# A change to a kernel

A Trainium2 kernel in raw Bass. Each change is traced through the code before it is run; then its result is given, and at the end why.

## The inputs

From the reference program:

~~~python
kernel_name = 'mk_conv_attn_hybrid_d4_conv_nchw512_r2_e3ce12'
~~~

The reference program's inputs, by name, type and shape:

~~~text
x: float32 [4, 256, 32, 32]
L0_conv_g_w: float32 [1, 256]
L0_conv_g_b: float32 [1]
L0_conv_theta_w: float32 [1, 256]
L0_conv_theta_b: float32 [1]
L0_conv_phi_w: float32 [1, 256]
L0_conv_phi_b: float32 [1]
L0_conv_w_w: float32 [256, 1]
L0_conv_w_b: float32 [256]
L0_conv_bn_gamma: float32 [256]
L0_conv_bn_beta: float32 [256]
L0_conv_bn_mean: float32 [256]
L0_conv_bn_var: float32 [256]
L0_conv_fc1_w: float32 [32, 256]
L0_conv_fc2_w: float32 [256, 32]
L1_conv_Wq: float32 [256, 256]
L1_conv_Wkv: float32 [512, 256]
L1_conv_Wo: float32 [256, 256]
L1_conv_bo: float32 [256]
L2_attn_ip_w: float32 [256, 256]
L2_attn_ip_b: float32 [256]
L2_attn_fw_ln_g: float32 [2, 256]
L2_attn_fw_ln_b: float32 [2, 256]
L2_attn_fw_slow_w: float32 [2, 776, 256]
L2_attn_fw_out_w: float32 [2, 256, 256]
L2_attn_ff_ln_g: float32 [256]
L2_attn_ff_ln_b: float32 [256]
L2_attn_ff_w1: float32 [1024, 256]
L2_attn_ff_b1: float32 [1024]
L2_attn_ff_w2: float32 [256, 1024]
L2_attn_ff_b2: float32 [256]
L2_ffn_input_patterns: float32 [1024, 256]
L2_ffn_process_input_weights: float32 [512, 1024]
L2_ffn_process_values: float32 [512, 128]
L2_ffn_output_input_weights: float32 [1024, 128]
L2_ffn_output_patterns: float32 [1024, 256]
L3_attn_w_qkv: float32 [256, 768]
L3_attn_conv_w: float32 [8, 8]
L3_attn_conv_b: float32 [8]
L3_attn_bn_gamma: float32 [8]
L3_attn_bn_beta: float32 [8]
L3_attn_w_out: float32 [256, 256]
L3_attn_b_out: float32 [256]
L3_ffn_w1: float32 [8, 256, 512]
L3_ffn_b1: float32 [8, 512]
L3_ffn_w2: float32 [8, 512, 256]
L3_ffn_b2: float32 [8, 256]
L3_ffn_wg: float32 [256, 8]
L3_ffn_bg: float32 [8]
~~~

## The kernel

This version passes the check below. Parts that the changes do not touch are left out, as marked.

~~~python
from contextlib import ExitStack
import concourse.bass as bass
from concourse import mybir
ALU = mybir.AluOpType
ACT = mybir.ActivationFunctionType
AX = mybir.AxisListType
F32 = mybir.dt.float32
P = 128
B, C, HW = 4, 256, 1024
T = B * HW
CH = C // P
GROUP = 512
NG = T // GROUP
TILE = 128
NT = T // TILE
HEADS, DH = 8, 32
# ... lines 17 to 22 left out
class Steps:
    def __init__(self, eng, sem):
        self.eng, self.sem, self.n = eng, sem, 0
    def clear(self):
        self.eng.sem_clear(self.sem)
        self.n = 0
    def mark(self, ins):
        ins.then_inc(self.sem, 1)
        self.n += 1
    def sync(self):
        self.eng.wait_ge(self.sem, self.n)
    def done(self, ins):
        ins.then_inc(self.sem, 1)
        self.n += 1
        self.eng.wait_ge(self.sem, self.n)
# ... lines 38 to 45 left out
        self.X = self.sb("X", [P, CH, T])
# ... lines 47 to 50 left out
        self.psum = ctx.enter_context(nc.psum_tensor("psum", [P, 8, 512], F32))
        self.bank = [self.psum[:, i, :] for i in range(8)]
    def sb(self, name, shape, ctx=None):
        return (ctx or self.ctx).enter_context(self.nc.sbuf_tensor(name, shape, F32))
# ... lines 55 to 58 left out
    def credit(eng, sem, n):
        eng.sem_inc(sem, n)
# ... lines 61 to 64 left out
    def const(self, name, lo=0, hi=P):
        return self.K[lo:hi, CONST[name], :]
# ... lines 67 to 86 left out
    nc, d, X = k.nc, k.d, k.X
# ... lines 88 to 90 left out
        sb = lambda n, s: k.sb(n, s, ctx)
# ... lines 92 to 107 left out
        st = sb("c_st", [P, CH, 2, 6])
# ... lines 109 to 119 left out
        s_w, s_map, s_th, s_pool, s_fc1, s_hid, s_fc2, s_exp, s_gst, s_gavg, s_gvar, s_gsd, s_pg, s_img = (
            k.sem("s_c_" + n) for n in "w map th pool fc1 hid fc2 exp gst gavg gvar gsd pg img".split())
        s_var, s_std, s_vps, s_vm, s_ops, s_om, s_dch = (
            k.sem("s_c_" + n) for n in "var std vps vm ops om dch".split())
        bank = k.bank
# ... lines 125 to 273 left out
def norm_stage(k, name, src, dst, gain=None, shift=None):
# ... lines 275 to 277 left out
        sq = k.sb(f"{name}_sq", [P, 2, CH, GROUP], ctx)
        var = k.sb(f"{name}_var", [P, 2, GROUP], ctx)
        rstd = k.sb(f"{name}_rstd", [P, 2, GROUP], ctx)
        s_mean, s_cen, s_sq, s_msq, s_var, s_std, s_dch = (
            k.sem(f"s_{name}_{n}") for n in "mean cen sq msq var std dch".split())
        bank = k.bank
# ... lines 284 to 345 left out
def dense_stage(k, name, w_dram, src, dst, bias=None, add=False):
# ... lines 347 to 349 left out
        s_w, s_mm, s_out = (k.sem(f"s_{name}_{n}") for n in "w mm out".split())
        bank = k.bank
# ... lines 352 to 384 left out
def ffn_stage(k, H, Y):
# ... lines 386 to 388 left out
    with ExitStack() as ctx:
# ... lines 390 to 393 left out
        s_w, s_up, s_relu, s_down, s_out = (k.sem(f"s_ff_{n}") for n in "w up relu down out".split())
        bank = k.bank
        with nc.Block() as block:
# ... lines 397 to 422 left out
            def _(act):
                act.wait_ge(s_w, 48)
                with act.Fori(0, NG // 2) as i:
                    for u in range(2):
                        for f in range(FT):
                            act.wait_ge(s_up, i * 2 * FT + u * FT + f + 1)
                            act.activation(hid[:, u, f, :], bank[f % 4][:, :], ACT.Relu,
                                           bias=b1[:, f:f + 1]).then_inc(s_relu, 1)
# ... lines 431 to 442 left out
def fast_weight_stage(k, layer, H):
# ... lines 444 to 446 left out
    QKN = 2 * C
    with ExitStack() as ctx:
        sb = lambda n, s: k.sb(f"{n_}_{n}", s, ctx)
# ... lines 450 to 465 left out
        keep = sb("keep", [P, NT])
# ... lines 467 to 472 left out
        bank = k.bank
# ... lines 474 to 477 left out
        rows = lambda c: slice(32 * c, 32 * c + 32)
        with nc.Block() as block:
# ... lines 480 to 488 left out
            def _(pe):
                def project(i):
                    pe.wait_ge(s_staged, i + 1)
                    for b, (lo, hi) in ((0, (0, QKN)), (3, (QKN, 3 * C + HEADS))):
                        for h in range(CH):
                            mm = pe.matmul(bank[b][:, 0:hi - lo], stage[:, h, :], w[:, h, lo:hi],
                                           start=(h == 0), stop=(h == CH - 1))
                    mm.then_inc(s_proj, 1)
                def turn(i, u):
                    pe.wait_ge(s_qk, i + 1)
                    for c in range(4):
                        pe.transpose(bank[2][:, P * c:P * c + P], qk[:, u, P * c:P * c + P], k.const("ident"))
                    for c in range(2):
                        mm = pe.transpose(bank[5][:, P * c:P * c + P], rhs[:, 1, P * c:P * c + P],
                                          k.const("ident"))
                    mm.then_inc(s_tr, 1)
# ... lines 505 to 528 left out
                def propagate(i, it):
                    for g in range(2):
# ... lines 531 to 535 left out
                        src = (rk if it else r0)[g]
# ... lines 537 to 638 left out
            def _(act):
                def exponentials(i):
                    act.wait_ge(s_dif, i + 1)
                    act.activation(ex[:, :], dif[:, :], ACT.Exp)
                    act.activation(eb[:, 0, :], bank[3][:, C:C + HEADS], ACT.Exp, scale=-1.0).then_inc(s_exp, 1)
                def turned(i, u):
                    act.wait_ge(s_tr, i + 1)
                    def split(per_head, src):
                        for j in range(HG):
                            last = act.activation(per_head[rows(j), :, j, :],
                                                  src[rows(j), :].rearrange("p (g t) -> p g t", g=2), ACT.Copy)
                        last.then_inc(s_trc, 1)
                    kt, bt, qt = bank[2][:, C:QKN], bank[5][:, 0:C], bank[2][:, 0:C]
# ... lines 652 to 683 left out
            def _(dve):
# ... lines 685 to 704 left out
                def masked(i, g):
                    dve.wait_ge(s_gram, i * 2 + g + 1)
                    L, Lt = (grid(bk(g)[:, :]) for bk in (BL, BT))
                    own.mark(dve.tensor_tensor(l8t[g][:, :, :], Lt, over("m8t"), ALU.mult))
                    own.mark(dve.tensor_tensor(l8[g][:, :, :], L, over("m8"), ALU.mult))
                    own.done(dve.tensor_tensor(loff[g][:, :, :], L, over("moff"), ALU.mult))
                    dve.tensor_tensor(z1[g][:, :, :], over("ident"), l8t[g][:, :, :],
                                      ALU.subtract).then_inc(s_l8, 1)
# ... lines 713 to 840 left out
def pattern_stage(k, H, unsure):
    nc, d = k.nc, k.d
    FAR = 2.0 ** 100
    N_IN, N_PROC, N_OUT, D_PV = 1024, 512, 1024, 128
    IN, PROC, OUT = (N_IN, 128, 4, 0), (N_PROC, 64, 4, 1), (N_OUT, 128, 5, 2)
    with ExitStack() as ctx:
        sb = lambda n, s: k.sb(f"pt_{n}", s, ctx)
# ... lines 848 to 869 left out
        bank, psum = k.bank, k.psum
        flat = lambda ap: ap.rearrange("p b n -> p (b n)")
        NR = NT // 4
        X, Y = 0, 2
# ... lines 874 to 877 left out
        with nc.Block() as block:
# ... lines 879 to 920 left out
            def _(pe):
# ... lines 922 to 929 left out
                def turn(v, u, job):
                    pe.wait_ge(s_k, job + 1)
                    pe.wait_ge(s_tc, job + 1)
                    for c in range(N_IN // P):
                        mm = pe.transpose(bank[2 + c // 4][:, P * (c % 4):P * (c % 4) + P],
                                          kept[:, v + u, P * c:P * c + P], k.const("ident"))
                    mm.then_inc(s_t, 1)
                    pe.wait_ge(s_tc, job + 2)
# ... lines 938 to 992 left out
            def _(act):
                def gelu(v, u, n, src, ready, at, sig):
                    act.wait_ge(ready, at)
                    act.activation(acts[:, v + u, 0:n], src, ACT.Gelu,
                                   accum_out=total[:, v + u:v + u + 1]).then_inc(sig, 1)
# ... lines 998 to 1006 left out
                def after_process(i, v, last):
                    for u in range(2):
                        act.wait_ge(s_top, 4 * i + v + u + 1)
                        act.activation(ex[:, u, :], acts[:, v + u, 0:N_PROC], ACT.Exp,
                                       bias=top[:, u:u + 1]).then_inc(s_ex, 1)
# ... lines 1012 to 1046 left out
            def _(dve):
# ... lines 1048 to 1052 left out
                def kth_largest(v, layer):
                    n, keep, counts, row = layer
# ... lines 1055 to 1095 left out
                    both(lambda u: dve.scalar_tensor_tensor(pick[:, u, :], num[:, 0, :], near[:, u, 0:1],
                                                            best[:, u, :], ALU.is_equal, ALU.mult,
                                                            accum_out=kth[:, u, 1:2]))
# ... lines 1099 to 1101 left out
                    both(lambda u: dve.scalar_tensor_tensor(eq7[:, u, :], num[:, 1, 0:7], near[:, u, 1:2],
                                                            eq7[:, u, :], ALU.is_equal, ALU.mult,
                                                            accum_out=sg[:, u, 4:5]))
# ... lines 1105 to 1114 left out
                def process(i, v):
                    for u in range(2):
                        dve.wait_ge(s_gp, 4 * i + v + u + 2)
                        dve.tensor_reduce(top[:, u:u + 1], acts[:, v + u, 0:N_PROC], AX.X, ALU.max,
                                          negate=True).then_inc(s_top, 1)
# ... lines 1120 to 1124 left out
                    both(lambda u: dve.scalar_tensor_tensor(side[:, u, 0:N_PROC], over[:, u, 0:N_PROC], 1.0,
                                                            ex[:, u, :], ALU.mult, ALU.mult,
                                                            accum_out=tot[:, u, 0:1]))
# ... lines 1128 to 1132 left out
                def round_(i, last=False):
# ... lines 1134 to 1144 left out
                    dve.wait_ge(s_k, 8 * i + (10 if not last else 8))
# ... lines 1146 to 1151 left out
                dve.wait_ge(s_k, 2)
# ... lines 1153 to 1159 left out
def unsure_stage(k, unsure, flag):
    nc = k.nc
    s_sum, s_flag = k.sem("s_us_sum"), k.sem("s_us_flag")
    with nc.Block() as block:
        @block.tensor
        def _(pe):
# ... lines 1166 to 1168 left out
            mm.then_inc(s_sum, 1)
        @block.vector
        def _(dve):
            dve.wait_ge(s_sum, 1)
# ... lines 1173 to 1175 left out
def search_stage(k, H):
    nc, d = k.nc, k.d
    TAKEN = -(2.0 ** 100)
    N_IN, N_PROC, N_OUT, D_PV = 1024, 512, 1024, 128
    K_IN, K_PROC, K_OUT = 128, 64, 128
    with ExitStack() as ctx:
        sb = lambda n, s: k.sb(f"ps_{n}", s, ctx)
# ... lines 1183 to 1191 left out
        ex = sb("ex", [P, N_PROC]); tot = sb("tot", [P, 2])
        agg = sb("agg", [P, TILE])
        (s_w, s_staged, s_a, s_g, s_k, s_t, s_tc, s_p, s_gp, s_top, s_ex, s_kp, s_tp, s_tpc, s_ag, s_agc,
         s_o, s_go, s_ko, s_to, s_toc, s_y, s_x, s_dch) = (k.sem(f"s_ps_{n}") for n in (
             "w staged a g k t tc p gp top ex kp tp tpc ag agc o go ko to toc y x dch").split())
        bank, psum = k.bank, k.psum
        with nc.Block() as block:
            @block.sync
            def _(sp):
                for to, n in ((w_in, "pt_in"), (w_proc, "pt_proc"), (w_val, "pt_val"), (w_out, "pt_out")):
                    sp.dma_start(to[:, :, :], d[n]).then_inc(s_w, 16)
                sp.dma_start(w_oi[:, :], d["pt_oi"]).then_inc(s_w, 16)
            @block.gpsimd
            def _(pool):
                with pool.Fori(0, NT) as i:
                    pool.wait_ge(s_a, i + 1)
                    pool.tensor_copy(stage[:, :, :], H[:, :, bass.ds(i * TILE, TILE)]).then_inc(s_staged, 1)
            @block.tensor
            def _(pe):
                pe.wait_ge(s_w, 80)
                k.credit(pe, s_a, 1)
                with pe.Fori(0, NT) as i:
# ... lines 1214 to 1219 left out
                    mm.then_inc(s_a, 1)
                    pe.wait_ge(s_k, i + 1)
# ... lines 1222 to 1224 left out
                    mm.then_inc(s_t, 1)
# ... lines 1226 to 1255 left out
            def _(act):
                flat = lambda ap: ap.rearrange("p b n -> p (b n)")
                k.credit(act, s_go, 1)
                with act.Fori(0, NT) as i:
                    act.wait_ge(s_a, i + 2)
                    act.activation(acts[:, :], flat(psum[:, 0:2, :]), ACT.Gelu).then_inc(s_g, 1)
                    act.wait_ge(s_t, i + 1)
                    act.activation(flat(keptT[:, :, :]), flat(psum[:, 2:4, :]), ACT.Copy).then_inc(s_tc, 1)
# ... lines 1264 to 1266 left out
                    act.activation(ex[:, :], acts[:, 0:N_PROC], ACT.Exp, bias=top[:, 0:1]).then_inc(s_ex, 1)
                    act.wait_ge(s_tp, i + 1)
                    act.activation(flat(keptT[:, 0:4, :]), bank[5], ACT.Copy).then_inc(s_tpc, 1)
                    act.wait_ge(s_ag, i + 1)
                    act.activation(agg[:, :], bank[6][:, 0:TILE], ACT.Copy).then_inc(s_agc, 1)
                    act.wait_ge(s_o, i + 1)
                    act.activation(acts[:, :], flat(psum[:, 0:2, :]), ACT.Gelu).then_inc(s_go, 1)
                    act.wait_ge(s_to, i + 1)
                    act.activation(flat(keptT[:, :, :]), flat(psum[:, 2:4, :]), ACT.Copy).then_inc(s_toc, 1)
            @block.vector
            def _(dve):
                own = Steps(dve, s_dch)
                def take(n, count, first=None):
                    own.done(dve.memset(best[:, :], 0.0))
                    for r in range(count // 8):
                        src = (left if r else acts)[:, 0:n]
# ... lines 1283 to 1286 left out
                with dve.Fori(0, NT) as i:
# ... lines 1288 to 1290 left out
                    dve.scalar_tensor_tensor(kept[:, :], left[:, :], TAKEN, acts[:, :], ALU.is_equal,
                                             ALU.mult).then_inc(s_k, 1)
# ... lines 1293 to 1295 left out
                    dve.wait_ge(s_ex, i + 1)
# ... lines 1297 to 1299 left out
                    dve.tensor_scalar(kept[:, 0:N_PROC], kept[:, 0:N_PROC], tot[:, 1:2], None,
                                      ALU.mult).then_inc(s_kp, 1)
                    dve.wait_ge(s_go, i + 2)
                    take(N_OUT, K_OUT)
                    dve.scalar_tensor_tensor(kept[:, :], left[:, :], TAKEN, acts[:, :], ALU.is_equal,
                                             ALU.mult).then_inc(s_ko, 1)
                    dve.wait_ge(s_y, i + 1)
                    dve.tensor_copy(H[:, :, bass.ds(i * TILE, TILE)],
                                    bank[7][:, 0:CH * TILE].rearrange("p (h t) -> p h t", h=CH)).then_inc(s_x, 1)
                dve.wait_ge(s_x, NT)
@stage
def head_mixing_stage(k, H):
    nc, d = k.nc, k.d
    QT_, QB = 16, 128
# ... lines 1314 to 1351 stand in the diff
                sp.dma_start(qmask[:, :, :], d["hm_qmask"]).then_inc(s_w, 16)
                sp.dma_start(cbcol[:, :], d["hm_cbcol"]).then_inc(s_w, 16)
# ... lines 1354 to 1439 stand in the diff
                                    g = 4 * o + j
# ... lines 1441 to 1559 stand in the diff
                cb = k.V[:, VEC["conv_b"], :]
                own.done(dve.tensor_scalar(st[:, 6, :], bank[1][:, 0:CH], 1.0 / (float(B) * HW * HW), None, ALU.mult))
                own.done(dve.tensor_tensor(st[:, 6, :], st[:, 6, :], cb, ALU.subtract))
                own.done(dve.scalar_tensor_tensor(st[:, 2, :], st[:, 1, :], -2.0, st[:, 6, :], ALU.mult, ALU.add))
                own.done(dve.tensor_tensor(st[:, 2, :], st[:, 2, :], st[:, 6, :], ALU.mult))
                own.done(dve.tensor_tensor(st[:, 2, :], st[:, 2, :], st[:, 0, :], ALU.add))
                dve.tensor_scalar(st[:, 3, :], st[:, 2, :], EPS, None, ALU.add).then_inc(s_var, 1)
                dve.wait_ge(s_sd, 1)
                own.done(dve.reciprocal(st[:, 5, :], st[:, 4, :]))
                own.done(dve.tensor_tensor(st[:, 5, :], st[:, 5, :], k.V[:, VEC["bn3_gamma"], :], ALU.mult))
                own.done(dve.scalar_tensor_tensor(st[:, 6, :], st[:, 6, :], -1.0, st[:, 5, :], ALU.mult, ALU.mult))
                own.done(dve.tensor_tensor(st[:, 6, :], st[:, 6, :], k.V[:, VEC["bn3_beta"], :], ALU.add))
                for h in range(CH):
                    own.done(dve.tensor_scalar(toff[:, h, :], vsum[:, :, h], st[:, 6, h:h + 1], None, ALU.mult))
# ... lines 1574 to 1579 left out
def expert_stage(k, H):
    nc, d, X = k.nc, k.d, k.X
    E, F = 8, 512
    FT = F // P
    with ExitStack() as ctx:
        sb = lambda n, s: k.sb(f"ex_{n}", s, ctx)
# ... lines 1586 to 1588 left out
        one = sb("one", [E, E, P])
# ... lines 1590 to 1595 left out
        (s_w, s_staged, s_lg, s_lgc, s_sub, s_exp, s_gate, s_gt, s_gtc, s_bc, s_up, s_relu, s_hid, s_down, s_out,
         s_dch) = (k.sem(f"s_ex_{n}") for n in names)
        bank = k.bank
        with nc.Block() as block:
            @block.sync
            def _(sp):
                for to, n in ((wg[:, :, :], "ex_wg"), (bg[:, :], "ex_bg"), (one[:, :, :], "ex_one"),
                              (b2[:, :], "ex_b2"), (b1[:, :, :], "ex_b1"), (w1[:, :, :, :], "ex_w1"),
                              (w2[:, :, :, :], "ex_w2")):
                    sp.dma_start(to, d[n]).then_inc(s_w, 16)
            @block.gpsimd
            def _(pool):
                with pool.Fori(0, NT) as i:
                    pool.wait_ge(s_lg, i + 1)
                    pool.tensor_copy(stage[:, :, :], H[:, :, bass.ds(i * TILE, TILE)]).then_inc(s_staged, 1)
# ... lines 1611 to 1661 left out
            def _(act):
# ... lines 1663 to 1665 left out
                act.activation(ge[:, :, :], cmp_[:, :, :], ACT.Exp).then_inc(s_exp, 1)
                for c in range(NT // 4):
                    act.wait_ge(s_gt, c + 1)
                    act.activation(gT[:, GROUP * c:GROUP * c + GROUP], bank[c % 4][0:E, :], ACT.Copy).then_inc(s_gtc, 1)
                with act.Fori(0, NG) as g:
                    for e in range(E):
                        for f in range(FT):
# ... lines 1673 to 1675 left out
                            act.activation(r[:, e % 2, f, :], bank[f], ACT.Relu,
                                           bias=b1[:, e, f:f + 1]).then_inc(s_relu, 1)
# ... lines 1678 to 1724 left out
def pattern_layer(k, H):
    with ExitStack() as ctx:
        unsure = k.sb("unsure", [P, 2], ctx)
        flag = ctx.enter_context(k.nc.sbuf_tensor("flag", [1, 1], mybir.dt.int32))
# ... lines 1729 to 1731 left out
        rows = k.nc.values_load(flag[:, :], min_val=0, max_val=2 ** 20)
# ... lines 1733 to 1738 left out
def store_stage(k, out, src=None):
    nc = k.nc
    s = k.sem("s_stored")
    src = k.X if src is None else src
    with nc.Block() as block:
        @block.sync
        def _(sp):
            for h in range(CH):
                sp.dma_start(out[:, P * h:P * h + P, :].rearrange("b p n -> p b n"),
                             src[:, h, :].rearrange("p (b n) -> p b n", b=B)).then_inc(s, 16)
            sp.wait_ge(s, 16 * CH)
def program(nc, d, out):
    with ExitStack() as ctx:
# ... lines 1752 to 1754 left out
        H = k.sb("H", [P, CH, T])
# ... lines 1756 to 1779 left out
    return np.ascontiguousarray(np.stack([m[n].astype(np.float32) for n in CONST], 1))
def layout(inputs):
# ... lines 1782 to 1784 left out
    rows = lambda w: w.reshape(w.shape[0] // P, P, w.shape[1]).transpose(1, 0, 2)
# ... lines 1786 to 1812 left out
        out[f"slow{n}"] = rows(np.concatenate(cols, 0).T)
        out[f"fo{n}"] = rows(a["L2_attn_fw_out_w"][n].T)
    out["ff_w1"] = rows(a["L2_attn_ff_w1"].T)
    out["ff_w2"] = rows(a["L2_attn_ff_w2"].T)
    start = np.zeros((3, 2, 6), np.float32)
    for row, (n, slope) in enumerate(((1024, 2.884), (512, 2.884), (1024, 3.3))):
        width = 400 / (0.3989 * 0.206 * n)
        start[row, 0] = np.array([slope, 0, slope - width, 0, slope + width, 0]) / n
        start[row, 1] = [0, 0, 0, 400, 0, -400]
    out["pt_start"] = np.repeat(start[None], P, 0)
    num = np.stack([np.arange(8), np.arange(1, 9), np.array([1, -1, 0, 0, 0, 0, 0, 0])])
    out["pt_num"] = np.repeat(num[None].astype(np.float32), P, 0)
    out["pt_in"] = rows(a["L2_ffn_input_patterns"].T)
    out["pt_proc"] = rows(a["L2_ffn_process_input_weights"].T)
# ... lines 1827 to 1836 stand in the diff
    out["hm_out"] = rows(a["L3_attn_w_out"])
    out["ex_w1"] = a["L3_ffn_w1"].reshape(8, CH, P, 512).transpose(2, 0, 1, 3)
    out["ex_w2"] = a["L3_ffn_w2"].reshape(8, 4, P, C).transpose(2, 0, 1, 3)
    out["ex_b1"] = a["L3_ffn_b1"].reshape(8, 4, P).transpose(2, 0, 1)
    out["ex_b2"] = a["L3_ffn_b2"]
    out["ex_wg"] = rows(a["L3_ffn_wg"])
    out["ex_bg"] = np.repeat(a["L3_ffn_bg"][None], P, 0)
    out["ex_one"] = np.repeat(np.eye(8, dtype=np.float32)[:, :, None], P, 2)
    out["ff_b1"] = a["L2_attn_ff_b1"].reshape(-1, P).T
    return {n: np.ascontiguousarray(w) for n, w in out.items()}
def kernel(**inputs):
    import concourse.bacc as bacc
    from concourse.bass_utils import run_bass_kernel_spmd
# ... lines 1850 to 1858 left out
~~~

## The check

Each version is built for the chip and then run in the instruction-level simulator with its race detector on. The run must end, and the outputs must be finite and agree with the reference within bounds. A version can fail by a data race, a semaphore race, a deadlock, NaN or inf, wrong values, a read of memory that it has not written, or a refusal by the build. The simulator fills memory that was never written with NaN and refuses most reads of bytes that still belong to an earlier tile.

## Change 1, to the kernel above

~~~diff
--- before.py
+++ after.py
@@ -1314,38 +1314,44 @@
     NQ = QB // QT_
     NB = HW // QB
     MT = HW // P
+    NPAIR = HEADS // 2
+    TI = NB * NQ
     SCALE = float(DH) ** -0.5
     with ExitStack() as ctx:
         sb = lambda n, s: k.sb(f"hm_{n}", s, ctx)
-        w = sb("w", [P, CH, 3 * C])
+        w = sb("w", [P, CH, 2 * C])
+        wq = sb("wq", [P, CH, NPAIR, P])
         wcol = sb("wcol", [P, HEADS])
         wrow = sb("wrow", [P, CH, HEADS])
-        qmask = sb("qmask", [P, 4, QT_])
+        qmask = sb("qmask", [P, 2, QT_])
         kron = sb("kron", [P, HEADS, QT_])
         hb = sb("hb", [P, CH, HW])
-        q = sb("q", [P, CH, HW]); kt = sb("kt", [P, CH, HW]); v = sb("v", [P, MT, C])
-        qd = sb("qd", [P, 2, CH, 4, QT_])
+        q = sb("q", [P, NPAIR, HW]); kt = sb("kt", [P, NPAIR, 512]); v = sb("v", [P, MT, C])
+        qd = sb("qd", [P, 2, NPAIR, 2, QT_])
         ex = sb("ex", [P, 2, HW])
         nm = sb("nm", [P, 2]); rsum = sb("rsum", [P, 2]); rinv = sb("rinv", [P, 2])
         mix = sb("mix", [P, 2, HEADS * QT_])
+        Aq = sb("Aq", [P, 2, HW])
         A = sb("A", [P, MT, HEADS, QB])
         junk = sb("junk", [P, HW])
-        ssq = sb("ssq", [P, NQ]); ssum = sb("ssum", [P, NQ])
+        ssq = sb("ssq", [P, B * TI]); ssum = sb("ssum", [P, 1])
         cbcol = sb("cbcol", [P, 1])
         lane = sb("lane", [P, CH, P])
         sums = sb("sums", [P, 1])
         plus = sb("plus", [P, HW])
         vsum = sb("vsum", [P, B, CH])
         st = sb("st", [P, 8, CH]); toff = sb("toff", [P, CH, B])
-        names = "w kron hb proj qkv vproj vc vs vsc qd s nm ex mix a ac pv pvc ssq ssqd tot var sd dch pch ach img aq sum".split()
-        (s_w, s_kron, s_hb, s_proj, s_qkv, s_vproj, s_vc, s_vs, s_vsc, s_qd, s_s, s_nm, s_ex, s_mix, s_a, s_ac,
-         s_pv, s_pvc, s_ssq, s_ssqd, s_tot, s_var, s_sd, s_dch, s_pch, s_ach, s_img, s_aq, s_sum) = (
+        names = ("w kron hb q q_ev k k_ev v v_ev vs vs_ev qd s nm ex rinv mix aq cp sq run t ac pv pv_ev "
+                 "tot var sd dch pch").split()
+        (s_w, s_kron, s_hb, s_q, s_q_ev, s_k, s_k_ev, s_v, s_v_ev, s_vs, s_vs_ev, s_qd, s_s, s_nm, s_ex, s_rinv,
+         s_mix, s_aq, s_cp, s_sq, s_run, s_t, s_ac, s_pv, s_pv_ev, s_tot, s_var, s_sd, s_dch, s_pch) = (
              k.sem(f"s_hm_{n}") for n in names)
         bank, psum = k.bank, k.psum
         flat2 = lambda ap: ap.rearrange("p b n -> p (b n)")
         with nc.Block() as block:
             @block.sync
             def _(sp):
+                sp.dma_start(wq[:, :, :, :], d["hm_wq"]).then_inc(s_w, 16)
                 sp.dma_start(w[:, :, :], d["hm_w"]).then_inc(s_w, 16)
                 sp.dma_start(wcol[:, :], d["hm_wcol"]).then_inc(s_w, 16)
                 sp.dma_start(wrow[:, :, :], d["hm_wrow"]).then_inc(s_w, 16)
@@ -1354,86 +1360,99 @@
                 sp.dma_start(lane[:, :, :], d["hm_lane"]).then_inc(s_w, 16)
             @block.gpsimd
             def _(pool):
-                pool.wait_ge(s_w, 96)
+                def masked(b, i, u):
+                    pool.wait_ge(s_s, b * TI + i + 1)
+                    src = q[:, :, bass.ds(i * QT_, QT_)].unsqueeze(2).broadcast_to([P, NPAIR, 2, QT_])
+                    pool.tensor_tensor(qd[:, u, :, :, :], src,
+                                       qmask[:, :, :].unsqueeze(1).broadcast_to([P, NPAIR, 2, QT_]),
+                                       ALU.mult).then_inc(s_qd, 1)
+                def weights(b, i, u):
+                    pool.wait_ge(s_rinv, b * TI + i + 1)
+                    pool.tensor_tensor(mix[:, u, :], kron[:, :, :].rearrange("p g n -> p (g n)"),
+                                       rinv[:, u:u + 1].broadcast_to([P, HEADS * QT_]), ALU.mult).then_inc(s_mix, 1)
+                pool.wait_ge(s_w, 112)
+                pool.wait_ge(s_kron, 1)
+                k.credit(pool, s_s, 2)
                 with pool.Fori(0, B) as b:
-                    pool.wait_ge(s_vproj, b * 2 + 1)
+                    pool.wait_ge(s_v, b + 1)
                     pool.tensor_copy(hb[:, :, :], H[:, :, bass.ds(b * HW, HW)]).then_inc(s_hb, 1)
-                    with pool.Fori(0, NB) as n:
-                        pool.wait_ge(s_qkv, b * 4 + 4)
-                        for t in range(NQ):
-                            i = (b * NB + n) * NQ + t
-                            pool.wait_ge(s_s, i + 1)
-                            for h in range(CH):
-                                src = q[:, h, bass.ds(n * QB + t * QT_, QT_)].unsqueeze(1).broadcast_to([P, 4, QT_])
-                                last = pool.tensor_tensor(qd[:, t % 2, h, :, :], src, qmask[:, :, :], ALU.mult)
-                                if h == 0:
-                                    last.then_inc(s_pch, 1)
-                            last.then_inc(s_qd, 1)
+                    pool.wait_ge(s_q_ev, b * 8 + 8)
+                    masked(b, 0, 0)
+                    masked(b, 1, 1)
+                    with pool.Fori(0, TI // 2 - 1) as j:
+                        for u in range(2):
+                            masked(b, j * 2 + u + 2, u)
+                            weights(b, j * 2 + u, u)
+                    for u in range(2):
+                        weights(b, TI - 2 + u, u)
             @block.tensor
             def _(pe):
-                pe.wait_ge(s_w, 96)
-                k.credit(pe, s_vproj, 1)
-                k.credit(pe, s_s, 2)
+                pe.wait_ge(s_w, 112)
+                k.credit(pe, s_v, 1)
+                k.credit(pe, s_pv_ev, 2)
+                k.credit(pe, s_cp, 1)
                 with pe.Fori(0, B) as b:
-                    pe.wait_ge(s_hb, b + 1)
-                    pe.wait_ge(s_pvc, b * NB * 2 + 1)
-                    for m in range(2):
-                        for o in range(CH):
+                    def project():
+                        pe.wait_ge(s_hb, b + 1)
+                        pe.wait_ge(s_pv_ev, b * NB * 2 + 2)
+                        for pr in range(NPAIR):
                             for n in range(2):
                                 for h in range(CH):
-                                    mm = pe.matmul(bank[4 * m + 2 * o + n], w[:, h, C * m + P * o:C * m + P * o + P],
+                                    mm = pe.matmul(bank[2 * pr + n], wq[:, h, pr, :], hb[:, h, 512 * n:512 * n + 512],
+                                                   start=(h == 0), stop=(h == CH - 1))
+                                mm.then_inc(s_q, 1)
+                        for pr in range(NPAIR):
+                            pe.wait_ge(s_q_ev, b * 8 + pr + 1)
+                            for n in range(2):
+                                for h in range(CH):
+                                    mm = pe.matmul(bank[pr][64 * n:64 * n + 64, :], w[:, h, 64 * pr:64 * pr + 64],
                                                    hb[:, h, 512 * n:512 * n + 512], start=(h == 0), stop=(h == CH - 1))
-                                mm.then_inc(s_proj, 1)
-                    for m in range(MT):
-                        if m == 0:
-                            pe.wait_ge(s_qkv, b * 4 + 4)
-                        if m == 4:
-                            pe.wait_ge(s_ach, b * 4 + 4)
+                            mm.then_inc(s_k, 1)
+                        pe.wait_ge(s_q_ev, b * 8 + 8)
+                        for m in range(MT):
+                            if m == MT - 1:
+                                pe.wait_ge(s_k_ev, b * 4 + 4)
+                                pe.wait_ge(s_qd, b * TI + 2)
+                            for h in range(CH):
+                                mm = pe.matmul(bank[4 + m // 2][:, C * (m % 2):C * (m % 2) + C],
+                                               hb[:, h, P * m:P * m + P], w[:, h, C:2 * C],
+                                               start=(h == 0), stop=(h == CH - 1))
+                        mm.then_inc(s_v, 1)
+                    def value_sums():
+                        pe.wait_ge(s_v_ev, b * 2 + 2)
                         for h in range(CH):
-                            mm = pe.matmul(bank[m][:, 0:C], hb[:, h, P * m:P * m + P],
-                                           w[:, h, 2 * C:3 * C], start=(h == 0), stop=(h == CH - 1))
-                        if m % 4 == 3:
-                            mm.then_inc(s_vproj, 1)
-                    pe.wait_ge(s_vc, b * 2 + 2)
-                    for h in range(CH):
-                        for m in range(MT):
-                            mm = pe.matmul(bank[6][:, h:h + 1], v[:, m, P * h:P * h + P], k.const("one")[:, 0:1],
-                                           start=(m == 0), stop=(m == MT - 1))
-                    mm.then_inc(s_vs, 1)
-                    pe.wait_ge(s_vsc, b + 1)
-                    def scores(blk, t):
-                        pe.wait_ge(s_qd, blk * NQ + t + 1)
+                            for m in range(MT):
+                                mm = pe.matmul(bank[4][:, h:h + 1], v[:, m, P * h:P * h + P], k.const("one")[:, 0:1],
+                                               start=(m == 0), stop=(m == MT - 1))
+                        mm.then_inc(s_vs, 1)
+                        pe.wait_ge(s_vs_ev, b + 1)
+                    def scores(i, u):
+                        for pr in range(NPAIR):
+                            for c in range(2):
+                                mm = pe.matmul(bank[2 * u + c][32 * pr:32 * pr + 32, :],
+                                               qd[64 * c:64 * c + 64, u, pr, :, :].rearrange("p j n -> p (j n)"),
+                                               kt[64 * c:64 * c + 64, pr, :], start=True, stop=True)
+                        mm.then_inc(s_s, 1)
+                    def mixed(i, u, more):
+                        if more:
+                            pe.wait_ge(s_qd, b * TI + i + 3)
+                            pe.wait_ge(s_ex, b * TI + i + 1)
+                        pe.wait_ge(s_mix, b * TI + i + 1)
+                        pe.wait_ge(s_cp, b * TI + i + 1)
                         for c in range(2):
-                            for a in range(CH):
-                                mm = pe.matmul(bank[2 * (t % 2) + c][64 * a:64 * a + 64, :],
-                                               qd[:, t % 2, a, :, :].rearrange("p j n -> p (j n)"),
-                                               kt[:, a, 512 * c:512 * c + 512], start=True, stop=True)
-                        mm.then_inc(s_s, 1)
-                    def mixed(blk, t):
-                        pe.wait_ge(s_mix, blk * NQ + t + 1)
-                        if t:
-                            pe.wait_ge(s_ac, blk * NQ + t)
-                        for m in range(MT):
-                            mm = pe.matmul(bank[4 + m // 4][:, P * (m % 4):P * (m % 4) + P],
-                                           ex[:, t % 2, P * m:P * m + P], mix[:, t % 2, :], start=True, stop=True)
-                        mm.then_inc(s_a, 1)
-                        pe.wait_ge(s_sum, blk * NQ + t + 1)
-                        pe.wait_ge(s_ssq, blk * NQ + t + 1)
-                        if t == 0:
-                            pe.wait_ge(s_pvc, blk * 2 + 1)
-                        for c in range(2):
-                            mm = pe.matmul(bank[6 + c], mix[:, t % 2, :], ex[:, t % 2, 512 * c:512 * c + 512],
+                            mm = pe.matmul(bank[4 + c], mix[:, u, :], ex[:, u, 512 * c:512 * c + 512],
                                            start=True, stop=True)
                         mm.then_inc(s_aq, 1)
-                    def block_of_queries(n, last):
-                        blk = b * NB + n
-                        for t in range(NQ):
-                            mixed(blk, t)
-                            if not (last and t >= NQ - 2):
-                                scores(blk, t + 2)
-                        pe.wait_ge(s_ac, blk * NQ + NQ)
-                        pe.wait_ge(s_sum, blk * NQ + NQ + 1)
-                        pe.wait_ge(s_ssq, blk * NQ + NQ + 1)
+                    def turn(i, u, free=True):
+                        pe.wait_ge(s_cp, b * TI + i + 2)
+                        if free:
+                            pe.wait_ge(s_ac, b * TI + i)
+                        for m in range(MT):
+                            mm = pe.transpose(bank[6 + m // 4][:, P * (m % 4):P * (m % 4) + P],
+                                              Aq[:, u, P * m:P * m + P], k.const("ident"))
+                        mm.then_inc(s_t, 1)
+                    def values(n):
+                        pe.wait_ge(s_ac, b * TI + n * NQ + NQ)
                         for m in range(MT):
                             for o in range(CH):
                                 for j in range(4):
@@ -1441,119 +1460,156 @@
                                     mm = pe.matmul(bank[6 + o][32 * j:32 * j + 32, 0:QB], v[:, m, DH * g:DH * g + DH],
                                                    A[:, m, g, :], start=(m == 0), stop=(m == MT - 1))
                         mm.then_inc(s_pv, 1)
-                    scores(b * NB, 0)
-                    scores(b * NB, 1)
-                    with pe.Fori(0, NB - 1) as n:
-                        block_of_queries(n, False)
-                    block_of_queries(NB - 1, True)
-                pe.wait_ge(s_ssqd, B * NB + 1)
-                pe.wait_ge(s_pvc, B * NB * 2 + 1)
+                    def block_of_queries(n, first, last):
+                        for t in range(NQ):
+                            i = n * NQ + t
+                            more = not (last and t >= NQ - 2)
+                            mixed(i, t % 2, more)
+                            if t == 0 and not first:
+                                turn(i - 1, 1)
+                            if t == 1 and not first:
+                                values(n - 1)
+                            if t > 1:
+                                turn(i - 1, (t - 1) % 2)
+                            if more:
+                                scores(i + 2, t % 2)
+                            if t == 1:
+                                if not first:
+                                    pe.wait_ge(s_pv_ev, b * NB * 2 + n * 2 + 2)
+                                turn(i - 1, 0, free=not first)
+                    project()
+                    scores(0, 0)
+                    scores(1, 1)
+                    value_sums()
+                    block_of_queries(0, True, False)
+                    with pe.Fori(1, NB - 1) as n:
+                        block_of_queries(n, False, False)
+                    block_of_queries(NB - 1, False, True)
+                    turn(TI - 1, 1)
+                    values(NB - 1)
+                pe.wait_ge(s_run, B * TI + 1)
+                pe.wait_ge(s_dch, 1)
                 for h in range(CH):
-                    pe.matmul(bank[0][:, NQ * h:NQ * h + NQ], lane[:, h, :], ssum[:, :], start=True, stop=True)
+                    pe.matmul(bank[0][:, h:h + 1], lane[:, h, :], ssum[:, :], start=True, stop=True)
                     mm = pe.matmul(bank[1][:, h:h + 1], lane[:, h, :], sums[:, :], start=True, stop=True)
                 mm.then_inc(s_tot, 1)
             @block.scalar
             def _(act):
                 k.load_table(act, ACT.Exp)
-                k.credit(act, s_ssq, 1)
                 with act.Fori(0, B) as b:
-                    for j in range(2):
-                        for n in range(2):
-                            act.wait_ge(s_proj, b * 8 + 4 + 2 * j + n + 1)
-                            act.activation(kt[:, j, 512 * n:512 * n + 512], bank[4 + 2 * j + n],
-                                           ACT.Copy).then_inc(s_ach, 1)
-                    act.wait_ge(s_ach, b * 4 + 4)
-                    def exponentials(blk, t):
-                        act.wait_ge(s_nm, blk * NQ + t + 1)
-                        act.activation(ex[:, t % 2, :], flat2(psum[:, 2 * (t % 2):2 * (t % 2) + 2, :]), ACT.Exp,
-                                       bias=nm[:, t % 2:t % 2 + 1],
-                                       accum_out=rsum[:, t % 2:t % 2 + 1]).then_inc(s_ex, 1)
-                    def block_of_queries(n, last):
-                        blk = b * NB + n
-                        for t in range(NQ):
-                            if not (last and t == NQ - 1):
-                                exponentials(blk, t + 1)
-                            if t == 0:
-                                act.wait_ge(s_ssqd, blk + 1)
-                            act.wait_ge(s_sum, blk * NQ + t + 2)
-                            act.activation(junk[:, :], flat2(psum[:, 6:8, :]), ACT.Square,
-                                           accum_out=ssq[:, t:t + 1]).then_inc(s_ssq, 1)
-                            act.wait_ge(s_ssq, blk * NQ + t + 2)
-                    exponentials(b * NB, 0)
-                    with act.Fori(0, NB - 1) as n:
-                        block_of_queries(n, False)
-                    block_of_queries(NB - 1, True)
+                    def exponentials(i, u):
+                        act.wait_ge(s_nm, b * TI + i + 1)
+                        act.activation(ex[:, u, :], flat2(psum[:, 2 * u:2 * u + 2, :]), ACT.Exp,
+                                       bias=nm[:, u:u + 1], accum_out=rsum[:, u:u + 1]).then_inc(s_ex, 1)
+                    def squares(i, u):
+                        act.wait_ge(s_cp, b * TI + i + 2)
+                        act.activation(junk[:, :], Aq[:, u, :], ACT.Square,
+                                       accum_out=ssq[:, bass.ds(b * TI + i, 1)]).then_inc(s_sq, 1)
+                    def keep(i, u, fresh=False):
+                        act.wait_ge(s_aq, b * TI + i + 1)
+                        if not fresh:
+                            act.wait_ge(s_t, b * TI + i - 1)
+                            act.wait_ge(s_run, b * TI + i)
+                            act.wait_ge(s_sq, b * TI + i - 1)
+                        act.activation(Aq[:, u, :], flat2(psum[:, 4:6, :]), ACT.Copy).then_inc(s_cp, 1)
+                    for pr in range(NPAIR):
+                        act.wait_ge(s_q, b * 8 + 2 * pr + 2)
+                        act.activation(q[:, pr, 512:HW], bank[2 * pr + 1], ACT.Copy, scale=SCALE).then_inc(s_q_ev, 1)
+                    for pr in range(NPAIR):
+                        act.wait_ge(s_k, b * 4 + pr + 1)
+                        act.activation(kt[:, pr, :], bank[pr], ACT.Copy).then_inc(s_k_ev, 1)
+                    exponentials(0, 0)
+                    exponentials(1, 1)
+                    keep(0, 0, fresh=True)
+                    squares(0, 0)
+                    act.wait_ge(s_aq, b * TI + 1)
+                    exponentials(2, 0)
+                    keep(1, 1, fresh=True)
+                    with act.Fori(1, TI // 2 - 1) as j:
+                        for u in range(2):
+                            i = j * 2 + u
+                            squares(i - 1, 1 - u)
+                            act.wait_ge(s_aq, b * TI + i)
+                            exponentials(i + 1, 1 - u)
+                            keep(i, u)
+                    squares(TI - 3, 1)
+                    act.wait_ge(s_aq, b * TI + TI - 2)
+                    exponentials(TI - 1, 1)
+                    keep(TI - 2, 0)
+                    squares(TI - 2, 0)
+                    keep(TI - 1, 1)
+                    squares(TI - 1, 1)
                 act.wait_ge(s_var, 1)
                 act.activation(st[:, 4, :], st[:, 3, :], ACT.Sqrt).then_inc(s_sd, 1)
             @block.vector
             def _(dve):
-                own = Steps(dve, s_dch)
-                k.credit(dve, s_pvc, 1)
-                k.credit(dve, s_ssqd, 1)
-                dve.wait_ge(s_w, 96)
+                own = Steps(dve, s_pch)
+                dve.wait_ge(s_w, 112)
                 dve.tensor_tensor(kron[:, :, :], k.const("mkron").rearrange("p (g n) -> p g n", g=HEADS),
                                   wcol[:, :].unsqueeze(2).broadcast_to([P, HEADS, QT_]), ALU.mult).then_inc(s_kron, 1)
-                dve.wait_ge(s_kron, 1)
-                own.done(dve.memset(ssum[:, :], 0.0))
-                dve.memset(sums[:, :], 0.0).then_inc(s_sum, 1)
+                dve.memset(sums[:, :], 0.0).then_inc(s_run, 1)
+                dve.wait_ge(s_run, 1)
                 with dve.Fori(0, B) as b:
-                    own.clear()
-                    for o in range(CH):
-                        for n in range(2):
-                            dve.wait_ge(s_proj, b * 8 + 2 * o + n + 1)
-                            dve.tensor_scalar(q[:, o, 512 * n:512 * n + 512], bank[2 * o + n], SCALE, None,
-                                              ALU.mult).then_inc(s_qkv, 1)
+                    def maxima(i, u):
+                        dve.wait_ge(s_s, b * TI + i + 3)
+                        dve.tensor_reduce(nm[:, u:u + 1], flat2(psum[:, 2 * u:2 * u + 2, :]),
+                                          AX.X, ALU.max, negate=True).then_inc(s_nm, 1)
+                    def inverse(i, u):
+                        dve.wait_ge(s_ex, b * TI + i + 1)
+                        dve.reciprocal(rinv[:, u:u + 1], rsum[:, u:u + 1]).then_inc(s_rinv, 1)
+                    def running(i, u):
+                        dve.wait_ge(s_cp, b * TI + i + 2)
+                        dve.wait_ge(s_run, b * TI + i + 1)
+                        dve.tensor_scalar(plus[:, :], Aq[:, u, :], cbcol[:, :], sums[:, :],
+                                          ALU.add, ALU.add, accum_out=sums[:, :]).then_inc(s_run, 1)
+                    def evacuate(i, t):
+                        dve.wait_ge(s_t, b * TI + i + 1)
+                        dve.tensor_copy(A[:, :, :, QT_ * t:QT_ * t + QT_],
+                                        flat2(psum[:, 6:8, :]).rearrange("p (m g n) -> p m g n", m=MT, g=HEADS)
+                                        ).then_inc(s_ac, 1)
+                    def outputs(n):
+                        dve.wait_ge(s_pv, b * NB + n + 1)
+                        for o in range(CH):
+                            dve.tensor_copy(H[:, o, bass.ds(b * HW + n * QB, QB)],
+                                            bank[6 + o][:, 0:QB]).then_inc(s_pv_ev, 1)
+                    def block_of_queries(n, first, last):
+                        for t in range(NQ):
+                            i = n * NQ + t
+                            more = not (last and t == NQ - 1)
+                            if more:
+                                maxima(i + 1, (t + 1) % 2)
+                            if not (first and t == 0):
+                                running(i - 1, (t - 1) % 2)
+                            if more:
+                                inverse(i + 1, (t + 1) % 2)
+                            if t == 1 and not first:
+                                outputs(n - 1)
+                            if not (first and t == 0):
+                                evacuate(i - 1, (t - 1) % NQ)
+                    for pr in range(NPAIR):
+                        dve.wait_ge(s_q, b * 8 + 2 * pr + 1)
+                        dve.tensor_scalar(q[:, pr, 0:512], bank[2 * pr], SCALE, None, ALU.mult).then_inc(s_q_ev, 1)
+                    dve.wait_ge(s_v, b + 2)
                     for m in range(2):
-                        dve.wait_ge(s_vproj, b * 2 + m + 2)
-                        dve.tensor_copy(v[:, 4 * m:4 * m + 4, :], psum[:, 4 * m:4 * m + 4, 0:C]).then_inc(s_vc, 1)
+                        dve.tensor_copy(v[:, 4 * m:4 * m + 4, :],
+                                        psum[:, 4 + 2 * m:6 + 2 * m, :].rearrange("p b (m c) -> p (b m) c", c=C)
+                                        ).then_inc(s_v_ev, 1)
+                    maxima(0, 0)
                     dve.wait_ge(s_vs, b + 1)
                     dve.tensor_copy(vsum[:, bass.ds(b, 1), :].rearrange("p b h -> p (b h)"),
-                                    bank[6][:, 0:CH]).then_inc(s_vsc, 1)
-                    def maxima(blk, t):
-                        dve.wait_ge(s_s, blk * NQ + t + 3)
-                        dve.tensor_reduce(nm[:, t % 2:t % 2 + 1], flat2(psum[:, 2 * (t % 2):2 * (t % 2) + 2, :]),
-                                          AX.X, ALU.max, negate=True).then_inc(s_nm, 1)
-                    def weights(blk, t):
-                        dve.wait_ge(s_ex, blk * NQ + t + 1)
-                        own.done(dve.reciprocal(rinv[:, t % 2:t % 2 + 1], rsum[:, t % 2:t % 2 + 1]))
-                        dve.tensor_scalar(mix[:, t % 2, :], kron[:, :, :].rearrange("p g n -> p (g n)"),
-                                          rinv[:, t % 2:t % 2 + 1], None, ALU.mult).then_inc(s_mix, 1)
-                    def block_of_queries(n, last):
-                        blk = b * NB + n
-                        own.clear()
-                        def evacuate(t):
-                            dve.wait_ge(s_a, blk * NQ + t + 1)
-                            dve.tensor_copy(A[:, :, :, QT_ * t:QT_ * t + QT_],
-                                            flat2(psum[:, 4:6, :]).rearrange("p (m g n) -> p m g n", m=MT, g=HEADS)
-                                            ).then_inc(s_ac, 1)
-                        def running(t):
-                            dve.wait_ge(s_aq, blk * NQ + t + 1)
-                            dve.wait_ge(s_sum, blk * NQ + t + 1)
-                            dve.tensor_scalar(plus[:, :], flat2(psum[:, 6:8, :]), cbcol[:, :], sums[:, :],
-                                              ALU.add, ALU.add, accum_out=sums[:, :]).then_inc(s_sum, 1)
-                        for t in range(NQ):
-                            if not (last and t == NQ - 1):
-                                maxima(blk, t + 1)
-                            evacuate(t)
-                            if not (last and t == NQ - 1):
-                                weights(blk, t + 1)
-                            running(t)
-                        dve.wait_ge(s_pv, blk + 1)
-                        for o in range(CH):
-                            dve.tensor_copy(H[:, o, bass.ds(b * HW + n * QB, QB)],
-                                            bank[6 + o][:, 0:QB]).then_inc(s_pvc, 1)
-                        dve.wait_ge(s_ssq, blk * NQ + NQ + 1)
-                        dve.tensor_tensor(ssum[:, :], ssum[:, :], ssq[:, :], ALU.add).then_inc(s_ssqd, 1)
-                        dve.wait_ge(s_ssqd, blk + 2)
-                    maxima(b * NB, 0)
-                    weights(b * NB, 0)
-                    with dve.Fori(0, NB - 1) as n:
-                        block_of_queries(n, False)
-                    block_of_queries(NB - 1, True)
-                own.clear()
+                                    bank[4][:, 0:CH]).then_inc(s_vs_ev, 1)
+                    inverse(0, 0)
+                    block_of_queries(0, True, False)
+                    with dve.Fori(1, NB - 1) as n:
+                        block_of_queries(n, False, False)
+                    block_of_queries(NB - 1, False, True)
+                    running(TI - 1, 1)
+                    evacuate(TI - 1, NQ - 1)
+                    outputs(NB - 1)
+                dve.wait_ge(s_sq, B * TI)
+                dve.tensor_reduce(ssum[:, :], ssq[:, :], AX.X, ALU.add).then_inc(s_dch, 1)
                 dve.wait_ge(s_tot, 1)
-                own.done(dve.tensor_reduce(st[:, 0, :], bank[0][:, 0:CH * NQ].rearrange("p (h n) -> p h n", h=CH),
-                                           AX.X, ALU.add))
+                own.done(dve.tensor_copy(st[:, 0, :], bank[0][:, 0:CH]))
                 own.done(dve.tensor_reduce(st[:, 1, :], wrow[:, :, :], AX.X, ALU.add))
                 own.done(dve.tensor_scalar(st[:, 0, :], st[:, 0, :], 1.0 / (float(B) * HW * HW), None, ALU.mult))
                 own.done(dve.tensor_scalar(st[:, 1, :], st[:, 1, :], 1.0 / HW, None, ALU.mult))
@@ -1827,10 +1883,11 @@
     out["pt_val"] = rows(a["L2_ffn_process_values"])
     out["pt_oi"] = a["L2_ffn_output_input_weights"].T
     out["pt_out"] = rows(a["L2_ffn_output_patterns"])
-    out["hm_w"] = rows(a["L3_attn_w_qkv"])
+    out["hm_w"] = rows(a["L3_attn_w_qkv"][:, C:])
+    out["hm_wq"] = np.repeat(rows(a["L3_attn_w_qkv"][:, :C]).reshape(P, CH, 4, 1, 64), 2, 3).reshape(P, CH, 4, P)
     out["hm_wcol"] = np.repeat(a["L3_attn_conv_w"].T, P // HEADS, 0)
     out["hm_wrow"] = np.repeat(a["L3_attn_conv_w"], DH, 0).reshape(CH, P, HEADS).transpose(1, 0, 2)
-    out["hm_qmask"] = np.repeat((np.arange(P)[:, None, None] // DH == np.arange(4)[None, :, None]), 16, 2).astype(np.float32)
+    out["hm_qmask"] = np.repeat((np.arange(P)[:, None, None] % 64 // DH == np.arange(2)[None, :, None]), 16, 2).astype(np.float32)
     out["hm_cbcol"] = np.repeat(a["L3_attn_conv_b"], P // HEADS)[:, None]
     mine = np.arange(P)[:, None, None] // 16 == np.arange(CH)[None, :, None] * 4 + np.arange(P)[None, None, :] // DH
     out["hm_lane"] = mine.astype(np.float32)
~~~

### Trace

1. The diff in order.
   - Constants NPAIR=4, TI=64. Buffers `w` narrowed, `wq`, `Aq` new, `q` [P,4,1024], `kt` [P,4,512], `qd`, `qmask`, `ssq` reshaped. Semaphores renamed, one more DMA (112).
   - Pool: `masked`, `weights`, credit on `s_s`.
   - PE: `project` (banks 0-7), `value_sums` (bank 4), `scores` (0-3), `mixed` (4,5), `turn` and `values` (6,7).
   - ACT: half of the q evacuation, `kt`, `exponentials`, `squares`, `keep`.
   - DVE: the other half of q, `v`, `maxima`, `inverse`, `running`, `evacuate`, `outputs`, final sums.
   - Layout: `hm_w`, `hm_wq`, `hm_qmask`.

2. Does it fit? The large stage buffers come to about 109 KiB: A 32, q 16, w+wq 8, hb, kt, v, ex and Aq 8 each, junk and plus 4 each, and about 5 of small ones. X and H add 64, about 173 KiB in all against roughly 208 usable. The constants are small, so space is not close.

3. Is the head layout right? `hm_wq` repeats each 64-column pair, so q partitions 0-63 and 64-127 both hold heads 2pr and 2pr+1. `kt` rows 0-63 hold tokens 0-511 and rows 64-127 hold tokens 512-1023. `scores` writes row 32pr+16j+n, which is head*16+n, matching `kron`. Mask `% 64 // DH` fits. Row tile c=0 writes only bank 2u and c=1 only bank 2u+1, so the two row tiles never share a bank. The k groups lie in different quadrants (64n), so their start flags are independent by the Trainium skill's PSUM page.

4. The steady pipeline, slot u of `qd`, `nm`, `ex`, `mix`.
   - `masked(i)` waits `s_s` >= b*64+i+1 with 2 credited, so scores i-2 have finished. At b=1, i=0 the value 65 means 63 scores, index 62, slot 0: right.
   - `scores(i+2)` follows `s_ex` >= i+1 and `s_qd` >= i+3. `exponentials(i+1)` follows `s_aq` >= i, so mixed(i-1) has released `ex`. `weights(i)` follows `s_rinv` i+1, hence ex(i), hence mixed(i-2). These hold.

5. `Aq` and banks 4,5. `mixed(i)` waits `s_cp` i+1, so keep(i-1) is done. `keep(i)` waits `s_t` i-1, `s_run` i and `s_sq` i-1, which cover readers i-2. Do the `fresh` keeps in b=1 have cover? The PE has turned 63 before the next projection, DVE ran running(63) before maxima(0), and ACT's own squares precede its q copies, whose increments lead through the score chain to `s_aq`. Closed.

6. Banks 6,7 and A, middle block n=3. At t=0 PE does turn(23). At t=1 it does mixed(25), values(2) after `s_ac` 24, scores(27), then waits `s_pv_ev` 8 = 2 credited + 6, then turn(24). DVE at t=1 does maxima(26), running(24), inverse(26), outputs(2), evacuate(24). maxima(26) needs scores(26), issued at PE t=0, so no cycle appears. A column 0 is rewritten only after outputs(2) saw `s_pv`. For n=0, `free=False` is covered by `s_v_ev`. The tail turn(63), values(7) matches evacuate(63), outputs(7).

7. Loop counts. ACT j runs 1 to 30, i = 2 to 61, giving exp 3 to 62; the prologue gives 0,1,2 and the tail 63. Keeps and squares each come to 64. Pool masks 0,1 then 2 to 63, and weights 0 to 63. `s_w` has 7 DMAs, 112. Balanced.

8. Credits now come from other engines: pool credits `s_s`, PE credits `s_cp` and `s_pv_ev`. The pool's credit precedes its first `s_qd`, and PE increments `s_s` only after that. ACT's first `s_cp` follows `s_aq`, and DVE's first `s_pv_ev` follows `s_pv`, both after PE's credits. Ordered.

9. The q evacuation. DVE: `dve.wait_ge(s_q, b * 8 + 2 * pr + 1)`, then reads `bank[2 * pr]` and does `.then_inc(s_q_ev, 1)`. ACT: `act.wait_ge(s_q, b * 8 + 2 * pr + 2)`, then reads `bank[2 * pr + 1]` and does `.then_inc(s_q_ev, 1)`. So two engines increment one semaphore with no wait between them. Waits for all 8 (`s_q_ev, b * 8 + 8`) are sound whatever the order.

10. PE also uses intermediate values: `pe.wait_ge(s_q_ev, b * 8 + pr + 1)` before k goes to `bank[pr]`. With b=0, pr=0 the wait is for 1 and should mean DVE has read bank 0. Can another increment meet it? All eight q groups are issued before this wait without waiting for an evacuation, so `s_q` can reach 8, and ACT can read bank 1 and raise `s_q_ev` to 1 while DVE has not finished bank 0. PE would then overwrite bank 0 under DVE. For pr=1 the value 2 can come from DVE's banks 0 and 2 with bank 1 unread by ACT. For pr=3 four increments can all be DVE's.

11. Does anything else order them? `s_hb` and `s_pv_ev` are waited before the q groups. Nothing ties ACT's first copy to DVE's: `s_q` 2 is raised by PE alone. The Trainium skill's overview page says the engines run in parallel and synchronize only through semaphores. In the usual timing evacuations follow the bank order and values come out right, but the count does not identify which bank was emptied. The fault stays open.

12. Final sums. `ssq` has 256 columns all written, and DVE waits `s_sq` 256. PE waits `s_run` 257 and `s_dch` 1, then fills column h of banks 0 and 1, read after `s_tot`. Nothing fails here.

13. Weighing: layout, space, liveness and the main pipeline close. One place remains, `s_q_ev`, whose partial counts may be met by ACT or DVE increments in either order. This is first a semaphore race in batch 0, with a possible bank 0 conflict as its consequence. The forecast is that the race detector reports the wait; a pass would need it to accept the order in which the increments happened to arrive.

Verdict before the run: it fails with a semaphore race (chance of passing: 20 in 100).

### Result

The version failed with a semaphore race.

~~~text
SemaphoreRace: PE (I-9508) waits for semaphore $104 s_hm_q_ev >= 1, which can be met by DVE (I-10702) (incremented it to 1) and also by DVE (I-10702) (incremented it to 1), DVE (I-10706) (incremented it to 3): on hardware the wait may pass after either.
~~~

## Trying a fix

Step 10 found it: PE I-9508 waits for `s_hm_q_ev` >= 1, the pr=0 wait, while DVE's I-10702 and I-10706 share that count with ACT. A repair must count every evacuation; `b * 8 + 8` does so without another semaphore, and covers all four pr.

~~~diff
--- before.py
+++ after.py
@@ -1403,5 +1403,5 @@
                                 mm.then_inc(s_q, 1)
                         for pr in range(NPAIR):
-                            pe.wait_ge(s_q_ev, b * 8 + pr + 1)
+                            pe.wait_ge(s_q_ev, b * 8 + 8)
                             for n in range(2):
                                 for h in range(CH):
~~~

All eight increments of a batch are now counted, so their order no longer matters, and the next batch's increments need later PE matmuls. All eight q groups are issued before the wait, so no cycle arises. Every other semaphore that takes both a credit and increments from different engines looks ordered. The remaining risk is a second fault hidden behind this early stop, in the long pipeline or in the values. Chance of passing: 77 in 100.

The patched version passed the check.

The run confirms the repair in the simulator, and the check reported no second fault behind it; the patched version was not run on a chip. The patch cures the fault but adds more order than needed: k for `bank[0]` now waits for all eight evacuations, which gives up the change's overlap of k with the later ones. The later wait for `b * 8 + 8` becomes redundant. "A repair must count every evacuation" is too strong: one semaphore per engine would also do, with each wait on that of the engine that reads `bank[pr]`.

## Why change 1 failed

Deciding rule: an increment that a wait does not count, and that could help to meet it in place of one that it counts, must be ordered after the wait or after the increments that the wait counts. The message prints only increments by DVE; that ACT raises the same count, ordered after neither the wait nor DVE's increments, is read from the printed code. In the earlier kernel only DVE raised `s_qkv` and only ACT raised `s_ach`, so a count fixed whose reads were done. A chip could be harmed: PE may write a bank under its reader, and the Trainium skill's PSUM page gives an error and wrong data for a collision (not run).

The trace in hindsight. The forecast before the first run was right. Steps 9 to 11 decided it. Recounted: 7 DMAs give 112; `s_pv_ev` 8 at n=3 is 2 credited plus 6; `s_run` 257 is 1 plus 256; `squares` and `keep` each come to 64 per batch. The pass of the patched version settles, for the simulator only, the doubts closed in steps 4 to 8 and 12. The bank 0 conflict that step 13 gives as a possible consequence was not reported; the wait for all eight evacuations removes its cause.

To carry over. When two engines increment one semaphore, check every wait on a partial count: each increment that it does not count, and that could help to meet it in place of one that it counts, must be ordered after the wait or after the increments that it counts. Where no other wait gives that order, wait for the full total or give each engine its own semaphore.
